# A change to a kernel

A Trainium2 kernel in raw Bass. Each change is traced through the code before it is run; then its result is given, and at the end why.

## The inputs

From the reference program:

~~~python
kernel_name = 'mk_decoder_preln_d2_seqx_r8_962f89'
~~~

The reference program's inputs, by name, type and shape:

~~~text
x: float32 [16, 64, 128]
ctx_1024: float32 [16, 64, 128]
mask_Bx1x1xS2_fk0: float32 [16, 1, 1, 64]
L0_attn_Wq: float32 [128, 128]
L0_attn_Wk: float32 [32, 128]
L0_attn_Wv: float32 [32, 128]
L0_attn_Wp: float32 [128, 128]
L0_attn_q_gain: float32 [16]
L0_xattn_Wq: float32 [128, 128]
L0_xattn_bq: float32 [128]
L0_xattn_Wk: float32 [128, 128]
L0_xattn_bk: float32 [128]
L0_xattn_Wv: float32 [128, 128]
L0_xattn_bv: float32 [128]
L0_xattn_Wo: float32 [128, 128]
L0_xattn_bo: float32 [128]
L0_ffn_gate_w: float32 [128, 8]
L0_ffn_w1: float32 [8, 128, 512]
L0_ffn_w2: float32 [8, 512, 128]
L0_ffn_w3: float32 [8, 128, 512]
L1_attn_Wqk_w: float32 [256, 128]
L1_attn_Wqk_b: float32 [256]
L1_attn_Wv_w: float32 [128, 128]
L1_attn_Wv_b: float32 [128]
L1_attn_Wn_w: float32 [16, 128]
L1_attn_Wn_b: float32 [16]
L1_attn_Wo_w: float32 [128, 128]
L1_attn_Wo_b: float32 [128]
L1_ffn_w1: float32 [128, 512]
L1_ffn_b1: float32 [512]
L1_ffn_w2: float32 [512, 128]
L1_ffn_b2: float32 [128]
~~~

## The kernel

This version passes the check below. Parts that the changes do not touch are left out, as marked.

~~~python
from contextlib import ExitStack
import numpy as np
import concourse.bass as bass
from concourse import mybir
F32 = mybir.dt.float32
BF16 = mybir.dt.bfloat16
I32 = mybir.dt.int32
ALU = mybir.AluOpType
ACT = mybir.ActivationFunctionType
X = mybir.AxisListType.X
P = 128
D = 128
BATCH, SEQ = 16, 64
NT = BATCH * SEQ // P
NQ = NT // 2
H, HD, NG, NR = 16, 8, 4, 4
E, F, FC = 8, 512, 4
# ... lines 18 to 20 left out
GRID256 = 1.5 * 2.0 ** 15
# ... lines 22 to 29 left out
DEEP = 3
# ... lines 31 to 35 left out
UNITS_OF = [(2 * n * P + E * (P - 1)) // P for n in SIZE]
UNITS = sum(UNITS_OF)
UNIT = [(g, j) for g in range(NGRP) for j in range(UNITS_OF[g])]
# ... lines 39 to 45 stand in the diff
    'X': -100, 'Y': 300, 'add': 100, 'again': -30, 'best': -10, 'bias': -30, 'blend0': -10, 'blend1': -30,
    'down': -300, 'exps': 10, 'front': -10, 'gT': -100, 'gTin': -300, 'gadd': -300, 'gains': -100, 'gate': 100,
    'gelu0': -100, 'gelu1': 300, 'gnorm': 30, 'got': 30, 'gpow': 300, 'gstats': 100, 'gu': -30, 'h': 300,
    'ha1': 100, 'home': -30, 'kept': 100, 'lgcopy': 300, 'logits': 300, 'maxT': 30, 'mix': -100, 'mults': -100,
    'near': -10, 'nexp': -300, 'nodes0': 300, 'nodes1': -30, 'norm': 30, 'pT': -10, 'pTin': 30, 'pad': 100,
# ... lines 51 to 57 stand in the diff
    'zout': -100, 'zpow': 300,}
LANDING = {'scat': 3.0, 'gath': 2.8, 'W': 5.0, 'X': 2.6, 'Y': 4.2}
AHEAD = 3
LATENCY = {"tensor": 0.26, "scalar": 0.12, "vector": 0.08, "pool": 0.06, "sp": 0.05}
WARM = 0.18
# ... lines 63 to 68 stand in the diff
    st = {}
    def add(name, i, engine, cost, after, bank=None, emptied_by=()):
        st[name, i] = (engine, cost, [a for a in after if a and a[1] >= 0], bank, emptied_by)
    where = {j: n for n, j in enumerate(JOBS)}
    a_jobs, d_jobs = ([n for n, (L, _) in enumerate(JOBS) if L == k] for k in "AD")
    for n, (L, t) in enumerate(JOBS):
        def before(name, n=n):
            return name, n - DEEP
        A, masked = L == "A", L != "D"
        k = a_jobs.index(n) if A else 0
        x_from = {"A": None, "B": ("update", where["A", t]), "D": ("comb", t)}[L]
# ... lines 80 to 107 stand in the diff
            add("qadd", n, "vector", 0.45, [("maxT", n)])
            add("again", n, "tensor", 1.56 if A else 1.05, [("qadd", n)], "FU", [("exps", n)])
            add("exps", n, "scalar", 1.07, [("again", n), before("values")])
        add("values", n, "tensor", 1.92, [("exps" if masked else "shift", n), L == "D" and ("add", n), A and ("qkvout", n),
# ... lines 112 to 126 stand in the diff
    add("gains", 0, "vector", 0.75, [])
    add("params", 0, "vector", 0.2, [("front", a_jobs[2])])
# ... lines 129 to 135 left out
        add("tnT", i, "tensor", 0.22, [("tn", i)], "Mp", [("tnin", i)])
# ... lines 137 to 175 left out
    for p in range(NQ):
# ... lines 177 to 191 left out
        for k in range(2):
            add(f"zh{k}", p, "tensor", 0.8, [("zTin", p), k == 1 and ("zh0", p)], ("Qp", "Mp")[k], [(f"ha{k}", p)])
# ... lines 194 to 202 stand in the diff
            turn_of[name, i] = name, last[name]
        last[name] = i
    for s in st:
        st[s][2][:] = [a for a in st[s][2] if a in st]
    return st, turn_of
def plan():
    st, turn_of = stages()
    followers, path = {}, {}
    for s, (_, _, after, _, _) in st.items():
# ... lines 212 to 226 left out
    missing = {s: len(st[s][2]) for s in st}
    for s in st:
# ... lines 229 to 235 stand in the diff
            empties.setdefault(r, []).append(s)
    def banks(s):
        return ("FU0", "FU1") if st[s][3] == "FU" else (st[s][3],)
    events = [(t, 1, ()) for t in free_at.values()]
    while events:
        now = min(e[0] for e in events)
# ... lines 242 to 254 left out
        for e in engines:
            can = [s for s in ready[e] if not any(full.get(k) for k in banks(s)) and turn_of.get(s) not in waiting] if free_at[e] <= now else []
            if e == "tensor" and not can and free_at[e] <= now and any(ev[2] for ev in events):
# ... lines 258 to 266 left out
                fill_at = now + PACE
                events.append((free_at[e], 1, ()))
            if can:
                s = max(can, key=lambda c: (urgency[c], c))
                ready[e].remove(s)
                order[e].append(s)
                waiting.discard(s)
# ... lines 274 to 280 stand in the diff
def build(nc, d, out):
    ctx = ExitStack()
    with ctx:
        def sb(name, shape, dt=F32):
            return ctx.enter_context(nc.sbuf_tensor(name, shape, dt))
        def sem(name):
            return ctx.enter_context(nc.semaphore(name))
        def carve(tensor):
            at = [0]
            def take(*shape):
# ... lines 291 to 301 left out
        ident, emask = const(P), const(4)
# ... lines 303 to 307 left out
        param = carve(params_a)
        w_qkv, w_p, gain = param(192), param(D), param(20)
        params = sb("params", [P, d["params"].shape[1]])
        param = carve(params)
        w_out, b_out = {}, {}
        w_q, w_k, w_v, b_q, b_k, b_v = {}, {}, {}, {}, {}, {}
        for L, n in (("B", D), ("D", D + H)):
            w_q[L], w_k[L], w_v[L], w_out[L] = param(2 * P), param(2 * P), param(n), param(D)
# ... lines 316 to 321 stand in the diff
        ones = sb("ones", [P, P])
        ones_b = sb("ones_b", [P, P], BF16)
# ... lines 324 to 328 left out
        alphas = sb("alphas", [P, 4])
        inv_alphas = sb("inv_alphas", [P, 4])
        alpha20 = sb("alpha20", [P, 20])
        cgain, sgain = sb("cgain", [P, 20, HD]), sb("sgain", [P, 20, HD])
        e20, ginv = sb("e20", [P, 20]), sb("ginv", [P, 4, 1])
        mask_row = sb("mask_row", [1, NT * P + P])
        shared = sb("keyT", [P, 8 * NT * P])
        keyT = shared[:, :].rearrange("p (c e n) -> p c e n", c=2, e=4)
        textv = sb("textv", [P, NT, H, AUG])
        stats = sb("stats", [P, NT, 6])
        mv = sb("mv", [P, NT, 2])
        powed = sb("powed", [P, 2, NT])
        rstd = sb("rstd", [P, NT])
# ... lines 342 to 344 left out
        small = sb("small", [P, 4])
        xn = sb("xn", [P, DEEP, D])
        xint = sb("xint", [P, DEEP, D])
        gam = sb("gam", [P, 4, 1])
        xnT = sb("xnT", [P, DEEP, P])
        xintT = sb("xintT", [P, DEEP, P], BF16)
        qkv = sb("qkv", [P, 2, 160])
        vn = sb("vn", [P, DEEP, D + H])
# ... lines 353 to 360 stand in the diff
        vtok = sb("vtok", [P, 4, NG, AUG])
        qT = sb("qT", [P, DEEP, 2, P])
        keys = sb("keys", [P, DEEP, 2, 4, P])
        pT = sb("pT", [P, DEEP, H, 64])
        rden = sb("rden", [P, H])
# ... lines 366 to 372 stand in the diff
        xall = sb("xall", [P, NT, D])
        xallT = sb("xallT", [P, 2, 2, P])
        xg = sb("xg", [P, WB, D])
# ... lines 376 to 397 left out
        mult = by_group("mult", lambda n, _: [P, 2, n], shared=False)
# ... lines 399 to 414 left out
        fo = sb("fo", [P, 2 * D])
# ... lines 416 to 418 left out
        Sp = ctx.enter_context(nc.psum_tensor("Sp", [P, 1024], F32))
        FU = ctx.enter_context(nc.psum_tensor("FU", [P, 2, 512], F32))
        Qp = ctx.enter_context(nc.psum_tensor("Qp", [P, 512], F32))
        Op = ctx.enter_context(nc.psum_tensor("Op", [P, 512], F32))
        Mp = ctx.enter_context(nc.psum_tensor("Mp", [P, 512], F32))
        AC = ctx.enter_context(nc.psum_tensor("AC", [P, 512], F32))
        dma_x, dma_text, dma_const, dma_param_a, dma_param = (sem(n) for n in (
            "x_loaded", "text_loaded", "consts_loaded", "params_a_loaded", "params_loaded"))
        w_loaded, xg_loaded, y_stored = ([sem(f"{n}{i}") for i in range(WB)] for n in ("w_loaded", "xg_loaded", "y_stored"))
# ... lines 428 to 433 left out
        tsum_ready, tnorm_ready, tn_ready = sem("tsum_ready"), sem("tnorm_ready"), sem("tn_ready")
        mask_loaded, tk_mm, tk_in, tv_mm, tv_in = (sem(n) for n in ("mask_loaded", "tk_mm", "tk_in", "tv_mm", "tv_in"))
# ... lines 436 to 442 stand in the diff
        Z = {n: sem("Z_" + n) for n in "b1_ready var_ready rstd_ready xn_ready xT_mm xT_in h_mm h_in node_ready f_ready gelu_ready out_mm fin".split()}
        Z["hq_ready"] = [sem(f"Z_hq_ready{k}") for k in range(2)]
# ... lines 445 to 447 left out
        def nth(n, kinds):
            return sum(k in kinds for k in kind[:n])
# ... lines 450 to 454 left out
        def _(sp):
            sp.dma_start(params_a[:, :], d["params_a"]).then_inc(dma_param_a, 16)
            sp.dma_start(text[:, :, :], d["ctx"].rearrange("(t p) n -> p t n", p=P)).then_inc(dma_text, 16)
            sp.dma_start(params[:, :], d["params"]).then_inc(dma_param, 16)
            sp.dma_start(mask_row[:, :], d["mask"]).then_inc(mask_loaded, 16)
# ... lines 460 to 483 left out
            pieces = dict(W=weights_in, X=rows_in, Y=rows_out)
# ... lines 485 to 492 left out
        def _(pool):
# ... lines 494 to 518 left out
                nc.gpsimd.tensor_tensor(x[:, t, :], x[:, t, :], b_out[kind[n]], ALU.add).then_inc(S["biased"], 1)
# ... lines 520 to 556 left out
            pieces = dict(h=unit_h, bias=add_out_bias, scat=scatter, gath=gather, rstd=rstd_one, rms=rms_power, tnorm=text_norms, prstd=rstd_experts, gpow=powers_match,
# ... lines 558 to 561 left out
        def _(pe):
            mm, tr = nc.tensor.matmul, nc.tensor.transpose
            reader = {}
            def fill(bank, *readers):
                for r in reader.get(bank, ()):
                    pe.wait_ge(*r)
                reader[bank] = readers
# ... lines 569 to 574 left out
            def gate_up(v):
                u, half = divmod(v, 2)
# ... lines 577 to 618 left out
            def project(n):
                L, b = kind[n], n % DEEP
                pe.wait_ge(S["xT_in"], n + 1)
                if L == "A":
                    if n == 0:
                        pe.wait_ge(tern_ready, 1)
# ... lines 625 to 631 stand in the diff
                if L == "D":
                    for c in range(2):
                        ins = mm(Qp[:, 256 + c * P:256 + c * P + P], w_k[L][:, c * P:c * P + P], xnT[:, b, :],
                                 start=True, stop=True)
                ins.then_inc(S["proj_mm"], 1)
            def project_values(n):
                fill("Mp", (S["added"], nth(n, "D") + 1))
                pe.wait_ge(S["xT_in"], n + 1)
# ... lines 640 to 652 stand in the diff
                pe.wait_ge(text_in, i + 1)
                pe.wait_ge(dma_param, 16)
# ... lines 655 to 657 left out
            def turn(n):
                b = n % DEEP
                fill("Qp", (S["took"], n + 1))
                pe.wait_ge(S["rotated"], nth(n, "A") + 1)
# ... lines 662 to 695 left out
            def scores(n):
                L = kind[n]
                fill("Sp", (S["shifted"], n + 1))
# ... lines 699 to 706 stand in the diff
                i = nth(n, "AB")
                fill("Mp", (S["q_shifted"], i + 1))
# ... lines 709 to 712 left out
            def scores_again(n):
# ... lines 714 to 719 left out
                by_key(n, FU, kind[n] != "A").then_inc(S["again_mm"], 1)
            def values(n):
# ... lines 722 to 803 left out
            def turn_last(p):
                pe.wait_ge(Z["xn_ready"], p + 1)
                turn_two(Qp, "Qp", xz, Z["xT_mm"], (Z["xT_in"], p + 1))
            def hidden(k):
                def piece(p):
                    bank, name = ((Qp, "Qp"), (Mp, "Mp"))[k]
                    fill(name, (Z["h_in"], 2 * p + k + 1))
                    pe.wait_ge(Z["xT_in"], p + 1)
# ... lines 812 to 815 left out
                    ins.then_inc(Z["h_mm"], 1)
                return piece
            def last_out(p):
                fill("Mp", (Z["fin"], p + 1))
                for k in range(2):
                    pe.wait_ge(Z["hq_ready"][k], p + 1)
# ... lines 822 to 828 stand in the diff
                        "Op": Op[:, 0:384], "Sp": Sp[:, 0:384]}[SPARE[k]]
                fill(SPARE[k])
                mm(bank, identb[:, :], causal_b[:, :].unsqueeze(1).to_broadcast([P, 6, 64]), start=True, stop=True)
            pieces = dict(keep_warm=keep_warm, xT=turn_x, proj=project, turn=turn, scores=scores, maxT=turn_max,
# ... lines 833 to 839 left out
        def _(act):
            act.dma_start(x[:, :, :], d["x"].rearrange("(t p) n -> p t n", p=P)).then_inc(dma_x, 16)
            act.dma_start(consts[:, :], d["consts"]).then_inc(dma_const, 16)
            def copy(o, i):
                return nc.scalar.activation(o, i, ACT.Copy)
            def copy_two(o, bank):
                return copy(o.rearrange("p t n -> p (t n)"), bank[:, 0:256])
            def unit_out(u):
# ... lines 848 to 851 left out
                copy(uu[:, u % NB, :], FU[:, u % 2, 256:512]).then_inc(C["u_in"], 1)
            def x_turned(n):
                b = n % DEEP
                act.wait_ge(S["xT_mm"], n + 1)
                if n >= DEEP:
# ... lines 857 to 862 stand in the diff
            def qkv_out(n):
                i = nth(n, "A")
                act.wait_ge(S["proj_mm"], n + 1)
                if i >= 2:
# ... lines 867 to 874 stand in the diff
                i = nth(n, "D")
                act.wait_ge(S["added"], i + 1)
                if i >= 4:
                    act.wait_ge(S["normed"], [m for m in range(n) if kind[m] == "D"][i - 4] + 1)
                nc.scalar.activation(nexp[:, i % 4, :], vn[:, n % DEEP, D:D + H], ACT.Exp, scale=-1.0).then_inc(S["n_in"], 1)
            def take(n):
                L, b = kind[n], n % DEEP
                if L == "A":
                    act.wait_ge(S["turn_mm"], nth(n, "A") + 1)
                else:
                    act.wait_ge(S["proj_mm"], n + 1)
                if n >= DEEP:
                    act.wait_ge(S["scores_mm"], n - DEEP + 1)
                    act.wait_ge(S["again_mm"], nth(n - DEEP + 1, "AB"))
                if L == "A":
# ... lines 890 to 892 left out
                    ins.then_inc(S["took"], 1)
                    return
# ... lines 895 to 910 stand in the diff
                i = nth(n, "AB")
                act.wait_ge(S["again_mm"], i + 1)
                if n >= DEEP:
                    act.wait_ge(S["pv_mm"], n - DEEP + 1)
                nc.scalar.activation(pT[:, n % DEEP, :, :].rearrange("p h q -> p (h q)"), FU[:, :, :].rearrange("p c n -> p (c n)"),
                                     ACT.Exp, scale=SCALE).then_inc(S["exps_ready"], 1)
            def y_turned(n):
                b = n % DEEP
                act.wait_ge(S["yT_mm"], n + 1)
                if n >= DEEP:
                    act.wait_ge(S["out_mm"], n - DEEP + 1)
                if kind[n] == "A":
                    nc.scalar.activation(yintT[:, b, :], AC[:, 0:P], ACT.Copy, bias=-MAGIC).then_inc(S["yT_in"], 1)
                else:
                    copy(yT[:, b, :], (AC if OUT_BANK[kind[n]] == "AC" else Op)[:, 0:P]).then_inc(S["yT_in"], 1)
# ... lines 926 to 985 left out
            pieces = dict(xTin=x_turned, qkvout=qkv_out, take=take, exps=exps, nexp=decay, tkin=text_keys_in,
                          yTin=y_turned,
                          textin=text_turned, tnin=tnorm_turned, pTin=quarter_turned, zexp=route_exps,
# ... lines 989 to 993 left out
        def _(dve):
            v = nc.vector
            count = [0]
            def link(ins):
                count[0] += 1
                ins.then_inc(step, 1)
                dve.wait_ge(step, count[0])
            def moments(tiles):
# ... lines 1002 to 1006 left out
                link(ins)
                tt = slice(tiles[0], tiles[-1] + 1)
# ... lines 1009 to 1018 stand in the diff
            for i, (a, b) in enumerate(parts):
                v.tensor_reduce(wabs[:, i:i + 1], w_qkv[:, a:b], X, ALU.add, apply_absolute_value=True)\
                    .then_inc(wabs_ready, 1)
            v.tensor_reduce(wabs[:, 3:4], w_p, X, ALU.add, apply_absolute_value=True).then_inc(wabs_ready, 1)
            def job_stats(n):
                L, t = kind[n], tile[n]
                if L == "B":
                    dve.wait_ge(S["x_updated"], job("A", t) + 1)
                if L == "D":
                    dve.wait_ge(C["x_updated"], t + 1)
# ... lines 1029 to 1050 left out
            def ternary(_):
                for i, (a, b) in enumerate(parts + ((192, 320),)):
                    src = w_qkv[:, a:b] if i < 3 else w_p
# ... lines 1054 to 1056 left out
                v.tensor_scalar(tern[:, :], tq[:, :], MAGIC, None, ALU.subtract).then_inc(tern_ready, 1)
            def gains(_):
# ... lines 1059 to 1066 left out
            def front(n):
                L, t, b = kind[n], tile[n], n % DEEP
                dve.wait_ge(S["rstd_ready"], n + 1)
                if n >= DEEP:
                    dve.wait_ge(S["xT_mm"], n - DEEP + 1)
                if L == "A":
# ... lines 1073 to 1080 stand in the diff
            def rotate_a(n):
                i = nth(n, "A")
                b = i % 2
                dve.wait_ge(S["qkv_in"], i + 1)
                if i:
                    dve.wait_ge(S["rms_ready"], i)
# ... lines 1087 to 1112 stand in the diff
                    dve.wait_ge(S["pv_mm"], n - DEEP + 1)
                    if kind[n - DEEP] == "D":
                        dve.wait_ge(S["n_in"], nth(n - DEEP + 1, "D"))
                v.tensor_tensor(vn[:, n % DEEP, :], Mp[:, 0:D + H], b_v["D"], ALU.add).then_inc(S["added"], 1)
# ... lines 1117 to 1121 left out
            def shift(n):
                dve.wait_ge(S["scores_mm"], n + 1)
                sc = Sp[:, :].rearrange("p (h k) -> p h k", h=H)
                if kind[n] == "D":
                    if n >= DEEP:
                        dve.wait_ge(S["pv_mm"], n - DEEP + 1)
# ... lines 1128 to 1137 left out
            def shift_queries(n):
# ... lines 1139 to 1143 left out
            def norm(n):
                L, b = kind[n], n % DEEP
                dve.wait_ge(S["pv_mm"], n + 1)
                if n >= DEEP:
                    dve.wait_ge(S["yT_mm"], n - DEEP + 1)
                if L == "D":
                    j = nth(n, "D")
                    dve.wait_ge(S["n_in"], j + 1)
                    v.tensor_tensor(y[:, b, :, :], Op[:, 0:D].rearrange("p (h c) -> p h c", c=HD),
                                    nexp[:, j % 4, :].unsqueeze(2).to_broadcast([P, H, HD]), ALU.mult).then_inc(S["normed"], 1)
                    return
                o = Op[:, 0:OW].rearrange("p (h c) -> p h c", c=AUG)
                if n:
                    dve.wait_ge(S["normed"], n)
                link(v.reciprocal(rden[:, :], o[:, :, HD]))
                v.tensor_tensor(y[:, b, :, :], o[:, :, 0:HD], rden[:, :].unsqueeze(2).to_broadcast([P, H, HD]), ALU.mult)\
                    .then_inc(S["normed"], 1)
            def quantise_y(n):
                i, b = nth(n, "A"), n % DEEP
# ... lines 1163 to 1176 stand in the diff
                    v.tensor_tensor(x[:, t, :], x[:, t, :], (AC if OUT_BANK[L] == "AC" else Op)[:, 0:D], ALU.add)\
                        .then_inc(S["x_updated"], 1)
            def two(t0):
                return x[:, t0:t0 + 2, :].rearrange("p t n -> p (t n)")
# ... lines 1181 to 1210 left out
            def table(g):
# ... lines 1212 to 1283 left out
            def nodes(p, k):
# ... lines 1285 to 1289 left out
                v.tensor_scalar(n_, f, MAGIC, MAGIC, ALU.add, ALU.subtract).then_inc(Z["node_ready"], 1)
                dve.wait_ge(Z["node_ready"], 2 * p + k + 1)
                v.scalar_tensor_tensor(f, f, 0.5, n_, ALU.add, ALU.subtract).then_inc(Z["f_ready"], 1)
            def blend(p, k):
                a, b = g0[:, k, :], g1[:, k, :]
                if p:
                    dve.wait_ge(Z["out_mm"], p)
                dve.wait_ge(Z["gelu_ready"], 2 * p + k + 1)
                dve.wait_ge(Z["f_ready"], 2 * p + k + 1)
# ... lines 1299 to 1301 left out
                v.tensor_scalar(hq[:, 2 * k:2 * k + 2, :].rearrange("p c n -> p (c n)"), b, GRID256, GRID256,
                                ALU.add, ALU.subtract).then_inc(Z["hq_ready"][k], 1)
            def finish(p):
# ... lines 1305 to 1314 stand in the diff
                link(v.reciprocal(norms[:, :], norms[:, :]))
            def with_params(_):
                dve.wait_ge(dma_param, 16)
                v.tensor_scalar(b1x[:, :], f_b1, FIX / 64, None, ALU.mult).then_inc(Z["b1_ready"], 1)
# ... lines 1319 to 1324 left out
            def experts_stats(q):
                dve.wait_ge(S["x_updated"], max(job("B", 2 * q), job("B", 2 * q + 1)) + 1)
# ... lines 1327 to 1342 left out
            def match_norm(p):
# ... lines 1344 to 1349 left out
                if p:
                    dve.wait_ge(Z["xT_mm"], p)
# ... lines 1352 to 1356 left out
            def add_rows(p):
                dve.wait_ge(G["got_mm"], p + 1)
                v.tensor_tensor(two(2 * p), two(2 * p), Op[:, 0:256], ALU.add).then_inc(G["x_updated"], 1)
                dve.wait_ge(G["x_updated"], p + 1)
                moments([2 * p, 2 * p + 1]).then_inc(Z["var_ready"], 1)
            def last_norm(p):
                dve.wait_ge(Z["rstd_ready"], p + 1)
                dve.wait_ge(G["xT_mm"], p + 1)
# ... lines 1365 to 1371 stand in the diff
                          home=home_slots, near=near, kept=keep, tern=ternary, gains=gains, tsum=text_sums, mults=mults, gate=gate, comb=combine, gstats=match_stats, gnorm=match_norm,
                          best=best_row, gadd=add_rows, znorm=last_norm, nodes0=lambda p: nodes(p, 0),
                          nodes1=lambda p: nodes(p, 1), blend0=lambda p: blend(p, 0), blend1=lambda p: blend(p, 1),
                          finish=finish)
            for stage, i in order["vector"]:
                pieces[stage](i)
def layout(a):
# ... lines 1379 to 1384 left out
    def slots(m, fill=0.0):
# ... lines 1386 to 1388 left out
    def wide(v, n=P):
        return np.broadcast_to(np.asarray(v, f).reshape(1, -1), (n, np.asarray(v).size))
    eye = np.eye(P, dtype=f)
    at = np.arange(P) % 64
    emask = (np.arange(P)[:, None] // 16 % 4 == np.arange(4)).astype(f)
    keep = np.arange(64)[None, :] <= at[:, None]
    keepT = at[:, None] <= np.arange(64)[None, :]
    inv = f(1.0) / np.power(f(10000.0), np.arange(0, HD, 2, dtype=f) / f(HD)).astype(f)
# ... lines 1397 to 1409 left out
    def column(b, ones=None):
        o = slots(b.reshape(1, -1)).reshape(H, 16)
        if ones:
            o[:, ones[0]] = ones[1]
        return o.reshape(2, P).T
    def split(c):
        return np.stack([np.where(emask[:, e:e + 1] > 0, c, f(0)) for e in range(4)], 2)
    params = [slots(a[n + "Wq"]), slots(a[n + "Wk"]), a[n + "Wv"], a[n + "Wo"]]
    params += [column(a[n + "bq"], (HD, 1.0)), split(column(a[n + "bk"], (AUG, -1.0))), wide(a[n + "bv"]), wide(a[n + "bo"])]
    wqk, bqk = a["L1_attn_Wqk_w"], a["L1_attn_Wqk_b"]
# ... lines 1420 to 1426 stand in the diff
    return {
        "mask": np.concatenate([aug, a["mask_Bx1x1xS2_fk0"].reshape(-1)])[None].astype(f),
# ... lines 1429 to 1449 left out
~~~

## The check

Each version is built for the chip and then run in the instruction-level simulator with its race detector on. The run must end, and the outputs must be finite and agree with the reference within bounds. A version can fail by a data race, a semaphore race, a deadlock, NaN or inf, wrong values, a read of memory that it has not written, or a refusal by the build. The simulator fills memory that was never written with NaN and refuses most reads of bytes that still belong to an earlier tile.

## Change 1, to the kernel above

~~~diff
--- before.py
+++ after.py
@@ -39,7 +39,7 @@
 UNITS_END = [sum(UNITS_OF[:g + 1]) for g in range(NGRP)]
 HALVES = UNITS * 2
 WROW = 3 * F
-WB = 3
+WB = 4
 JOBS = [(j[0], int(j[1])) for j in (
     "A0 A1 A3 A2 A4 B0 B1 B3 B2 A7 A6 A5 B4 B7 B6 B5 D0 D1 D3 D2 D4 D5 D6 D7").split()]
 URGENCY = {
@@ -51,7 +51,7 @@
     'pickT': -10, 'pickin': -300, 'pnorm': 30, 'projv': 300, 'prstd': 10, 'pstats': -30, 'qkvout': 100,
     'rank': 30, 'rms': -100, 'rotA': 100, 'rotB': 10, 'route': -10, 'rstd': 10, 'scat': 10, 'scores': 300,
     'shift': -10, 'sim': 300, 'slots': 10, 'stats': -30, 'table': -100, 'take': -100, 'tern': 10, 'text': 100,
-    'textin': -300, 'tk': 300, 'tkin': -300, 'tn': -300, 'tnT': -300, 'tnin': -30, 'tnorm': 30, 'tnorm2': -300,
+    'textin': -300, 'tk': 300, 'rotM': 10, 'keyd': 100, 'tkin': -300, 'tn': -300, 'tnT': -300, 'tnin': -30, 'tnorm': 30, 'tnorm2': -300,
     'tp0': 30, 'tp1': 10, 'tpin0': -10, 'tpin1': 10, 'turn': -10, 'tv': -300, 'tvin': 10, 'uo': -30,
     'update': 30, 'values': -300, 'xT': 30, 'xTin': -30, 'xgT': -10, 'xgTin': -100, 'yT': 10, 'yTin': 10,
     'yq': -100, 'ysave': -300, 'zT': -30, 'zTin': 300, 'zexp': 10, 'zh0': 10, 'zh1': 300, 'znorm': -100,
@@ -63,6 +63,8 @@
 PACE = 0.42
 REST = 1.5
 SPARE = ("FU0", "FU1", "AC", "Qp", "Mp", "Op", "Sp")
+RELOAD = 1.3
+TABLE = {"exps": 0, "nexp": 0, "zexp": 0, "uo": 0, "gelu0": 1, "gelu1": 1}
 START = {"vector": 10.3, "scalar": 6.0, "tensor": 9.3, "pool": 8.0, "sp": 14.0}
 OUT_BANK = {"A": "AC", "B": "AC", "D": "Op"}
 def stages():
@@ -80,28 +82,31 @@
         if n >= AHEAD:
             add("stats", n, "vector", 0.71, [x_from])
         add("rstd", n, "pool", 0.57, [("stats", n)])
-        add("front", n, "vector", 1.68 if A else 0.38, [("rstd", n), before("xT"), k >= 4 and ("rotB", a_jobs[k - 4])])
+        add("front", n, "vector", 1.3 if A else 0.38, [("rstd", n), before("xT"), k >= 4 and ("rotB", a_jobs[k - 4])])
         add("xT", n, "tensor", 0.1, [("front", n), before("proj"), before("projv")], "Mp", [("xTin", n)])
-        add("xTin", n, "scalar", 0.32, [("xT", n), before("proj"), before("projv")])
+        add("xTin", n, "scalar", 0.52 if A else 0.32, [("xT", n), before("proj"), before("projv")])
         filled = n > 0 and ("turn" if JOBS[n - 1][0] == "A" else "proj", n - 1)
         if A:
             add("proj", n, "tensor", 0.1, [("xTin", n), ("tern", 0), k >= 4 and ("values", a_jobs[k - 4])], "Mp", [("qkvout", n)])
             add("qkvout", n, "scalar", 0.72, [("proj", n), k >= 2 and ("rotB", a_jobs[k - 2])])
             add("rotA", n, "vector", 0.57, [("qkvout", n)])
             add("rms", n, "pool", 3.58, [("rotA", n)])
-            add("rotB", n, "vector", 1.43, [("rms", n), ("gains", 0), k >= 2 and ("turn", a_jobs[k - 2])])
+            add("rotM", n, "vector", 1.02, [("qkvout", n), ("gains", 0), k >= 2 and ("rotB", a_jobs[k - 2])])
+            add("rotB", n, "vector", 0.56, [("rms", n), ("rotM", n), k >= 2 and ("turn", a_jobs[k - 2])])
             add("turn", n, "tensor", 0.35, [("rotB", n), filled], "Qp", [("take", n)])
         else:
             add("bias", n, "pool", 0.45, [("front", n), ("params", 0)])
-            add("proj", n, "tensor", 0.45 if L == "B" else 0.9, [("xTin", n), filled], "Qp", [("take", n)])
+            add("proj", n, "tensor", 0.45 if L == "B" else 0.9, [("xTin", n), filled], "Qp", [("take", n), ("keyd", n)] if L == "D" else [("take", n)])
         if L == "D":
             add("projv", n, "tensor", 0.22, [("proj", n), before("values")], "Mp", [("add", n)])
             add("add", n, "vector", 0.34, [("projv", n)])
             add("nexp", n, "scalar", 0.3, [("add", n), d_jobs.index(n) >= 4 and ("norm", d_jobs[d_jobs.index(n) - 4])])
-        add("take", n, "scalar", {"A": 1.45, "B": 0.66, "D": 3.46}[L],
+        add("take", n, "scalar", {"A": 1.45, "B": 0.66, "D": 1.95}[L],
             [("turn" if A else "proj", n), before("scores"), before("again")])
+        if L == "D":
+            add("keyd", n, "vector", 0.75, [("proj", n), before("scores")])
         add("scores", n, "tensor", {"A": 1.34, "B": 0.8, "D": 1.05}[L],
-            [("take", n), L == "B" and ("tkin", 2 * (t // 4)), L == "B" and ("tkin", 2 * (t // 4) + 1)], "Sp", [("shift", n)])
+            [("take", n), ("keyd", n), *((L == "B" and ("tkin", 4 * (t // 4) + j)) for j in range(4))], "Sp", [("shift", n)])
         add("shift", n, "vector", 1.33 if masked else 1.25, [("scores", n), before("values"), before("maxT")])
         if masked:
             add("maxT", n, "tensor", 0.22, [("shift", n)], "Mp", [("qadd", n)])
@@ -112,15 +117,16 @@
                                           L == "B" and ("tvin", t // 2), before("yT")], "Op", [("norm", n)])
         add("norm", n, "vector", 0.33 if L == "D" else 0.62, [("values", n), before("yT"), L == "D" and ("nexp", n)])
         if A:
-            add("yq", n, "vector", 1.06, [("norm", n)])
+            add("yq", n, "vector", 1.12, [("norm", n)])
         ob = OUT_BANK[L]
         add("yT", n, "tensor", 0.1, [("yq" if A else "norm", n), before("out")], ob, [("yTin", n)])
         add("yTin", n, "scalar", 0.32, [("yT", n), before("out")])
         add("out", n, "tensor", 0.1 if A else 0.22, [("yTin", n)], ob, [("update", n)])
-        add("update", n, "vector", 0.58 if A else 0.33, [("out", n), ("bias", n)])
+        add("update", n, "vector", 0.36 if A else 0.33, [("out", n), ("bias", n)])
     for i in range(4):
-        add("tk", i, "tensor", 1.6, [("textin", i // 2 * 2), ("textin", i // 2 * 2 + 1), ("params", 0)], f"FU{i % 2}", [("tkin", i)])
-        add("tkin", i, "scalar", 2.84, [("tk", i)])
+        add("tk", i, "tensor", 1.6, [("textin", i // 2 * 2), ("textin", i // 2 * 2 + 1), ("params", 0)], "AC", [("tkin", 2 * i), ("tkin", 2 * i + 1)])
+        for j in range(2):
+            add("tkin", 2 * i + j, "scalar", 1.44, [("tk", i)])
         add("tv", i, "tensor", 0.45, [("textin", i), ("params", 0)], "Mp", [("tvin", i)])
         add("tvin", i, "vector", 0.45, [("tv", i)])
     add("tern", 0, "vector", 1.6, [])
@@ -194,9 +200,9 @@
             add(f"ha{k}", p, "scalar", 0.88, [(f"zh{k}", p), (f"nodes{k}", p - 1), *((("again", n) for n in range(len(JOBS))) if p == 0 else ()), k == 1 and ("ha0", p)])
             add(f"nodes{k}", p, "vector", 1.6, [(f"ha{k}", p), (f"blend{k}", p - 1), ("nodes0", p) if k else ("nodes1", p - 1)])
             add(f"blend{k}", p, "vector", 2.5, [(f"gelu{k}", p), ("zout", p - 1)])
-            add(f"gelu{k}", p, "scalar", (1.9, 1.25)[k], [(f"nodes{k}", p), (f"blend{k}", p - 1), ("gelu0", p) if k else ("gelu1", p - 1)])
-        add("zout", p, "tensor", 1.85, [("blend0", p), ("blend1", p)], "Mp", [("finish", p)])
-        add("finish", p, "vector", 1.2, [("zout", p)])
+            add(f"gelu{k}", p, "scalar", 1.27, [(f"nodes{k}", p), (f"blend{k}", p - 1), ("gelu0", p) if k else ("gelu1", p - 1)])
+        add("zout", p, "tensor", 2.1, [("blend0", p), ("blend1", p)], "Mp", [("finish", p)])
+        add("finish", p, "vector", 0.9, [("zout", p)])
     last, turn_of = {}, {}
     for name, i in sorted(st):
         if name in last:
@@ -229,7 +235,7 @@
         if not missing[s]:
             ready[st[s][0]].append(s)
     free_at = dict(START)
-    full, freed, empties, fill_at = {}, {}, {}, 0.0
+    full, freed, empties, fill_at, table = {}, {}, {}, 0.0, 0
     waiting = set(turn_of.values()) | set(turn_of)
     for s, (_, _, _, bank, emptied_by) in st.items():
         for r in emptied_by:
@@ -274,7 +280,9 @@
                 if st[s][3]:
                     for bank in banks(s):
                         full[bank] = len(st[s][4])
-                free_at[e] = now + st[s][1]
+                reload = e == "scalar" and TABLE.get(s[0], table) != table
+                table = TABLE.get(s[0], table) if e == "scalar" else table
+                free_at[e] = now + st[s][1] + RELOAD * reload
                 events += [(free_at[e], 1, ()), (free_at[e] + LATENCY[e] + LANDING.get(s[0], 0.0), 0, s)]
     assert sum(s in st for o in order.values() for s in o) == len(st)
     return order
@@ -316,6 +324,7 @@
             b_q[L], b_k[L], b_v[L], b_out[L] = param(2), param(2, 4), param(n), param(D)
         gate_w = param(E)
         f_w1, f_b1, f_w2, f_b2 = param(F), param(FC), param(FC, D), param(D)
+        bk_upper = param(1)
         wbuf = sb("wbuf", [P, WB, WROW])
         identb = sb("identb", [P, P], BF16)
         causal_b, causalT_b = sb("causal_b", [P, 64], BF16), sb("causalT_b", [P, 64], BF16)
@@ -353,8 +362,8 @@
         sq = sb("sq", [P, 2, 20, HD])
         rr = sb("rr", [P, 20])
         rms = sb("rms", [P, 2, 2, 20])
-        e_of = sb("e_of", [P, 4, 20])
-        qn, m1, m2 = (sb(n, [P, 20, HD]) for n in ("qn", "m1", "m2"))
+        m1, m2 = (sb(n, [P, 20, HD]) for n in ("m1", "m2"))
+        turned = sb("turned", [P, 2, 20, HD])
         gav = sb("gav", [P, 4, 1])
         qkpad = sb("qkpad", [P, 2, 24, 16])
         mpad = sb("mpad", [P, 2, H, 16])
@@ -366,7 +375,7 @@
         nexp = sb("nexp", [P, 4, H])
         y = sb("y", [P, DEEP, H, HD])
         yint = sb("yint", [P, DEEP, D])
-        ygam = sb("ygam", [P, DEEP, 1])
+        ygam, yscale = sb("ygam", [P, DEEP, 1]), sb("yscale", [P, DEEP, 1])
         yT = sb("yT", [P, DEEP, P])
         yintT = sb("yintT", [P, DEEP, P], BF16)
         qt = sb("qt", [P, D])
@@ -436,7 +445,7 @@
         text_mm, text_in, tn_mm, tn_in = sem("text_mm"), sem("text_in"), sem("tn_mm"), sem("tn_in")
         S = {n: sem("S_" + n) for n in (
             "var_ready rstd_ready xn_ready xT_mm xT_in proj_mm projv_mm turn_mm took scores_mm shifted maxT_mm q_shifted again_mm "
-            "exps_ready pv_mm normed quantised yT_mm yT_in out_mm x_updated biased qkv_in rms_ready rms_in rotated added n_in").split()}
+            "exps_ready pv_mm normed quantised yT_mm yT_in out_mm x_updated biased qkv_in rms_ready rms_in rotated added n_in gav_ready mixed keyed").split()}
         C = {n: sem("C_" + n) for n in "var_ready rstd_ready xn_ready xT_mm xT_in logits_mm lg_in hot_ready rank_mm rank_took slot_ready "
              "tab_ready home_ready z_ready zexp_ready mult_ready xgT_mm xgT_in gu_mm u_in gated h_ready down_mm y_saved x_updated".split()}
         G = {n: sem("G_" + n) for n in "var_ready powers_ready xn_ready xT_mm xT_in sim_mm pick_ready pickT_mm pickT_in got_mm x_updated".split()}
@@ -625,7 +634,10 @@
                     fill("Mp", (S["qkv_in"], nth(n, "A") + 1))
                     mm(Mp[:, 0:192], xintT[:, b, :], tern[:, 0:192], start=True, stop=True).then_inc(S["proj_mm"], 1)
                     return
-                fill("Qp", (S["took"], n + 1))
+                if L == "D":
+                    fill("Qp", (S["took"], n + 1), (S["keyed"], nth(n, "D") + 1))
+                else:
+                    fill("Qp", (S["took"], n + 1))
                 pe.wait_ge(dma_param, 16)
                 for c in range(2):
                     ins = mm(Qp[:, c * P:c * P + P], w_q[L][:, c * P:c * P + P], xnT[:, b, :], start=True, stop=True)
@@ -640,13 +652,13 @@
                 mm(Mp[:, 0:D + H], xnT[:, n % DEEP, :], w_v["D"], start=True, stop=True).then_inc(S["projv_mm"], 1)
             def text_keys(i):
                 half, c = divmod(i, 2)
-                fill(f"FU{c}", (tk_in, i + 1))
+                fill("AC", (tk_in, 2 * i + 2))
                 pe.wait_ge(text_in, 2 * half + 2)
                 pe.wait_ge(dma_param, 16)
                 pe.wait_ge(mask_loaded, 16)
-                mm(FU[:, c, :], w_k["B"][:, c * P:c * P + P],
+                mm(AC[:, :], w_k["B"][:, c * P:c * P + P],
                    textT[:, 4 * half:4 * half + 4, :].rearrange("p t n -> p (t n)"), start=True, stop=False)
-                mm(FU[:, c, :], mask_row[0:1, 0:P], mask_row[0:1, P + 512 * half:P + 512 * half + 512], start=False, stop=True)\
+                mm(AC[:, :], mask_row[0:1, 0:P], mask_row[0:1, P + 512 * half:P + 512 * half + 512], start=False, stop=True)\
                     .then_inc(tk_mm, 1)
             def text_values(i):
                 fill("Mp", (tv_in, i + 1))
@@ -699,8 +711,10 @@
                 if L == "A":
                     masked_out(Sp2, causal_b)
                 pe.wait_ge(S["took"], n + 1)
+                if L == "D":
+                    pe.wait_ge(S["keyed"], nth(n, "D") + 1)
                 if L == "B":
-                    pe.wait_ge(tk_in, 2 * (tile[n] // 4) + 2)
+                    pe.wait_ge(tk_in, 4 * (tile[n] // 4) + 4)
                 ins = by_key(n, Sp2, True) if L == "D" else by_query(n, L != "A")
                 ins.then_inc(S["scores_mm"], 1)
             def turn_max(n):
@@ -822,7 +836,8 @@
                 for i in range(2):
                     for c in range(FC):
                         ins = mm(Mp[:, P * i:P * i + P], hq[:, c, P * i:P * i + P], f_w2[:, c, :],
-                                 start=(c == 0), stop=(c == FC - 1))
+                                 start=(c == 0), stop=False)
+                    ins = mm(Mp[:, P * i:P * i + P], ones[0:1, :], f_b2[0:1, :], start=False, stop=True)
                 ins.then_inc(Z["out_mm"], 1)
             def keep_warm(k):
                 bank = {"FU0": FU[:, 0, 0:384], "FU1": FU[:, 1, 0:384], "AC": AC[:, 0:384], "Qp": Qp[:, 0:384], "Mp": Mp[:, 0:384],
@@ -857,6 +872,8 @@
                     act.wait_ge(S["proj_mm"], n - DEEP + 1)
                     act.wait_ge(S["projv_mm"], nth(n - DEEP + 1, "D"))
                 if kind[n] == "A":
+                    i = nth(n, "A") % 4
+                    nc.scalar.activation(gav[:, i, :], gam[:, i, :], ACT.Copy, scale=alphas[:, 2:3]).then_inc(S["gav_ready"], 1)
                     nc.scalar.activation(xintT[:, b, :], Mp[:, 0:P], ACT.Copy, bias=-MAGIC).then_inc(S["xT_in"], 1)
                 else:
                     copy(xnT[:, b, :], Mp[:, 0:P]).then_inc(S["xT_in"], 1)
@@ -867,8 +884,9 @@
                     act.wait_ge(S["rotated"], i - 1)
                 if i >= 4:
                     act.wait_ge(S["pv_mm"], [m for m in range(n) if kind[m] == "A"][i - 4] + 1)
-                nc.scalar.activation(sq[:, i % 2, :, :].rearrange("p s c -> p (s c)"), Mp[:, 0:160], ACT.Square)
-                copy(qkv[:, i % 2, :], Mp[:, 0:160])
+                act.wait_ge(S["gav_ready"], i + 1)
+                nc.scalar.activation(sq[:, i % 2, :, :].rearrange("p s c -> p (s c)"), Mp[:, 0:160], ACT.Square, scale=gam[:, i % 4, :])
+                nc.scalar.activation(qkv[:, i % 2, :], Mp[:, 0:160], ACT.Copy, scale=gam[:, i % 4, :])
                 nc.scalar.activation(vtok[:, i % 4, :, 0:HD], Mp[:, 160:192].rearrange("p (g c) -> p g c", c=HD), ACT.Copy,
                                      scale=gav[:, i % 4, :]).then_inc(S["qkv_in"], 1)
             def decay(n):
@@ -895,16 +913,15 @@
                 for c in range(2):
                     ins = nc.scalar.activation(qT[:, b, c, :], Qp[:, c * P:c * P + P], ACT.Identity, bias=b_q[L][:, c:c + 1])
                 if L == "D":
-                    for c in range(2):
-                        for e in range(4):
-                            ins = nc.scalar.activation(keys[:, b, c, e, :], Qp[:, 256 + c * P:256 + c * P + P], ACT.Identity,
-                                                       bias=b_k[L][:, c, e:e + 1], scale=emask[:, e:e + 1])
+                    for e in range(4):
+                        ins = nc.scalar.activation(keys[:, b, 0, e, :], Qp[:, 256:384], ACT.Identity,
+                                                   bias=b_k[L][:, 0, e:e + 1], scale=emask[:, e:e + 1])
                 ins.then_inc(S["took"], 1)
-            def text_keys_in(i):
-                half, c = divmod(i, 2)
-                act.wait_ge(tk_mm, i + 1)
-                for e in range(4):
-                    ins = nc.scalar.activation(keyT[:, c, e, 512 * half:512 * half + 512], FU[:, c, :], ACT.Identity,
+            def text_keys_in(j):
+                half, c = divmod(j // 2, 2)
+                act.wait_ge(tk_mm, j // 2 + 1)
+                for e in (2 * (j % 2), 2 * (j % 2) + 1):
+                    ins = nc.scalar.activation(keyT[:, c, e, 512 * half:512 * half + 512], AC[:, :], ACT.Identity,
                                                bias=b_k["B"][:, c, e:e + 1], scale=emask[:, e:e + 1])
                 ins.then_inc(tk_in, 1)
             def exps(n):
@@ -1009,10 +1026,12 @@
                 return v.tensor_scalar(powed[:, 0, tt], mv[:, tt, 1], LN_EPS, None, ALU.add)
             def normalise(o, t):
                 return v.tensor_scalar(o, x[:, t, :], mv[:, t, 0:1], rstd[:, t:t + 1], ALU.subtract, ALU.mult)
-            def quantise(src, g, inv, o):
+            def quantise(src, g, inv, o, scaled=None):
                 link(v.tensor_reduce(small[:, 0:1], src, X, ALU.max, apply_absolute_value=True))
                 link(v.tensor_scalar(g, small[:, 0:1], 1e-8, 1.0 / 127.0, ALU.max, ALU.mult))
                 link(v.reciprocal(inv, g))
+                if scaled is not None:
+                    v.tensor_tensor(scaled, g, alphas[:, 3:4], ALU.mult)
                 return v.tensor_scalar(o, src, inv, MAGIC, ALU.mult, ALU.add)
             dve.wait_ge(dma_param_a, 16)
             parts = ((0, 128), (128, 160), (160, 192))
@@ -1073,8 +1092,6 @@
                     link(normalise(xn[:, b, :], t))
                     i = nth(n, "A") % 4
                     ins = quantise(xn[:, b, :], gam[:, i, :], ginv[:, i, :], xint[:, b, :])
-                    v.tensor_tensor(gav[:, i, :], gam[:, i, :], alphas[:, 2:3], ALU.mult)
-                    ins = v.tensor_scalar(e_of[:, i, :], e20[:, :], ginv[:, i, :], ginv[:, i, :], ALU.mult, ALU.mult)
                     ins.then_inc(S["xn_ready"], 1)
                 else:
                     normalise(xn[:, b, :], t).then_inc(S["xn_ready"], 1)
@@ -1087,26 +1104,40 @@
                 if i >= 2:
                     dve.wait_ge(S["rms_in"], i - 1)
                 link(v.tensor_reduce(rr[:, :], sq[:, b, :, :], X, ALU.add))
-                v.scalar_tensor_tensor(rms[:, b, 0, :], rr[:, :], 1.0 / HD, e_of[:, i % 4, :], ALU.mult, ALU.add)\
+                v.scalar_tensor_tensor(rms[:, b, 0, :], rr[:, :], 1.0 / HD, e20[:, :], ALU.mult, ALU.add)\
                     .then_inc(S["rms_ready"], 1)
+            def rotate_m(n):
+                i = nth(n, "A")
+                b = i % 2
+                dve.wait_ge(S["qkv_in"], i + 1)
+                if i:
+                    dve.wait_ge(S["mixed"], i)
+                if i >= 2:
+                    dve.wait_ge(S["rotated"], i - 1)
+                qk = qkv[:, b, :].rearrange("p (s c) -> p s c", c=HD)
+                v.tensor_tensor(m1[:, :, :], qk, cgain[:, :, :], ALU.mult)
+                swapped = qk.rearrange("p s (u c) -> p s u c", u=2)[:, :, ::-1, :]
+                link(v.tensor_tensor(m2[:, :, :].rearrange("p s (u c) -> p s u c", u=2), swapped,
+                                     sgain[:, :, :].rearrange("p s (u c) -> p s u c", u=2), ALU.mult))
+                v.tensor_tensor(turned[:, b, :, :], m1[:, :, :], m2[:, :, :], ALU.add).then_inc(S["mixed"], 1)
             def rotate_b(n):
                 i = nth(n, "A")
                 b = i % 2
                 dve.wait_ge(S["rms_in"], i + 1)
-                if i:
-                    dve.wait_ge(S["rotated"], i)
-                qk = qkv[:, b, :].rearrange("p (s c) -> p s c", c=HD)
-                link(v.tensor_tensor(qn[:, :, :], qk, rms[:, b, 1, :].unsqueeze(2).to_broadcast([P, 20, HD]), ALU.mult))
+                dve.wait_ge(S["mixed"], i + 1)
                 if i >= 2:
                     dve.wait_ge(S["turn_mm"], i - 1)
-                v.tensor_tensor(m1[:, :, :], qn[:, :, :], cgain[:, :, :], ALU.mult)
-                swapped = qn[:, :, :].rearrange("p s (u c) -> p s u c", u=2)[:, :, ::-1, :]
-                link(v.tensor_tensor(m2[:, :, :].rearrange("p s (u c) -> p s u c", u=2), swapped,
-                                     sgain[:, :, :].rearrange("p s (u c) -> p s u c", u=2), ALU.mult))
-                v.tensor_tensor(qkpad[:, b, 0:16, 0:HD], m1[:, 0:16, :], m2[:, 0:16, :], ALU.add)
+                inverse = rms[:, b, 1, :].unsqueeze(2)
+                v.tensor_tensor(qkpad[:, b, 0:16, 0:HD], turned[:, b, 0:16, :], inverse[:, 0:16, :].to_broadcast([P, 16, HD]), ALU.mult)
                 v.tensor_tensor(qkpad[:, b, 16:24, 0:HD].rearrange("p (u g) c -> p u g c", u=2),
-                                m1[:, 16:20, :].unsqueeze(1).to_broadcast([P, 2, NG, HD]),
-                                m2[:, 16:20, :].unsqueeze(1).to_broadcast([P, 2, NG, HD]), ALU.add).then_inc(S["rotated"], 1)
+                                turned[:, b, 16:20, :].unsqueeze(1).to_broadcast([P, 2, NG, HD]),
+                                inverse[:, 16:20, :].unsqueeze(1).to_broadcast([P, 2, NG, HD]), ALU.mult).then_inc(S["rotated"], 1)
+            def upper_keys(n):
+                dve.wait_ge(S["proj_mm"], n + 1)
+                if n >= DEEP:
+                    dve.wait_ge(S["scores_mm"], n - DEEP + 1)
+                v.scalar_tensor_tensor(keys[:, n % DEEP, 1, :, :], Qp[:, 384:512].unsqueeze(1).to_broadcast([P, 4, P]), bk_upper,
+                                       emask.unsqueeze(2).to_broadcast([P, 4, P]), ALU.add, ALU.mult).then_inc(S["keyed"], 1)
             def add_bias(n):
                 dve.wait_ge(S["projv_mm"], nth(n, "D") + 1)
                 if n >= DEEP:
@@ -1163,14 +1194,13 @@
                 dve.wait_ge(S["normed"], n + 1)
                 if i:
                     dve.wait_ge(S["quantised"], i)
-                quantise(y[:, b, :, :].rearrange("p h c -> p (h c)"), ygam[:, b, :], small[:, 1:2], yint[:, b, :])\
+                quantise(y[:, b, :, :].rearrange("p h c -> p (h c)"), ygam[:, b, :], small[:, 1:2], yint[:, b, :], yscale[:, b, :])\
                     .then_inc(S["quantised"], 1)
             def update(n):
                 L, t, b = kind[n], tile[n], n % DEEP
                 dve.wait_ge(S["out_mm"], n + 1)
                 if L == "A":
-                    link(v.tensor_tensor(small[:, 3:4], ygam[:, b, :], alphas[:, 3:4], ALU.mult))
-                    v.scalar_tensor_tensor(x[:, t, :], AC[:, 0:D], small[:, 3:4], x[:, t, :], ALU.mult, ALU.add)\
+                    v.scalar_tensor_tensor(x[:, t, :], AC[:, 0:D], yscale[:, b, :], x[:, t, :], ALU.mult, ALU.add)\
                         .then_inc(S["x_updated"], 1)
                 else:
                     dve.wait_ge(S["biased"], nth(n, "BD") + 1)
@@ -1305,10 +1335,8 @@
                 dve.wait_ge(Z["out_mm"], p + 1)
                 if p:
                     dve.wait_ge(Z["fin"], p)
-                link(v.tensor_tensor(fo[:, :].rearrange("p (t n) -> p t n", t=2), Mp[:, 0:256].rearrange("p (t n) -> p t n", t=2),
-                                     f_b2.unsqueeze(1).to_broadcast([P, 2, D]), ALU.add))
-                link(v.tensor_scalar(fo[:, :], fo[:, :], GRID256, None, ALU.add))
-                v.scalar_tensor_tensor(two(2 * p), fo[:, :], GRID256, two(2 * p), ALU.subtract, ALU.add).then_inc(Z["fin"], 1)
+                link(v.tensor_scalar(fo[:, :], Mp[:, 0:256], GRID256, GRID256, ALU.add, ALU.subtract))
+                v.tensor_tensor(two(2 * p), two(2 * p), fo[:, :], ALU.add).then_inc(Z["fin"], 1)
             def text_inverse(_):
                 dve.wait_ge(tnorm_ready, 1)
                 link(v.tensor_scalar(norms[:, :], norms[:, :], 1e-12, None, ALU.max))
@@ -1365,7 +1393,7 @@
                 for i in range(2):
                     ins = normalise(xz[:, i, :], 2 * p + i)
                 ins.then_inc(Z["xn_ready"], 1)
-            pieces = dict(stats=job_stats, front=front, rotA=rotate_a, rotB=rotate_b, add=add_bias, shift=shift, qadd=shift_queries,
+            pieces = dict(stats=job_stats, front=front, rotA=rotate_a, rotM=rotate_m, rotB=rotate_b, add=add_bias, keyd=upper_keys, shift=shift, qadd=shift_queries,
                           tvin=text_values_in,
                           norm=norm, update=update, tnorm2=text_inverse, params=with_params,
                           tn=text_normalised, pstats=experts_stats, pnorm=experts_norm, lgcopy=logits_out, route=route, slots=slots, table=table, yq=quantise_y,
@@ -1420,7 +1448,7 @@
     params += [slots(wqk[:D].T), slots(wqk[D:].T), a["L1_attn_Wv_w"].T, a["L1_attn_Wn_w"].T, a["L1_attn_Wo_w"].T]
     params += [column(bqk[:D]), split(column(bqk[D:])), wide(a["L1_attn_Wv_b"]), wide(a["L1_attn_Wn_b"]), wide(a["L1_attn_Wo_b"])]
     params += [a["L0_ffn_gate_w"], a["L1_ffn_w1"],
-               a["L1_ffn_b1"].reshape(FC, P).T, a["L1_ffn_w2"].reshape(FC, P, D).transpose(1, 0, 2), wide(a["L1_ffn_b2"])]
+               a["L1_ffn_b1"].reshape(FC, P).T, a["L1_ffn_w2"].reshape(FC, P, D).transpose(1, 0, 2), wide(a["L1_ffn_b2"]), column(bqk[D:])[:, 1:2]]
     def side_by_side(parts):
         return np.ascontiguousarray(np.concatenate([np.asarray(i).reshape(P, -1) for i in parts], 1).astype(f, copy=False))
     aug = np.where(np.arange(P) % 16 == HD, f(-1e9 / np.float64(SCALE)), f(0))
~~~

### Trace

1. The hunks in order.
- `WB` 3 to 4: `wbuf`, `xg`, the `w_loaded`, `xg_loaded`, `y_stored` lists.
- `URGENCY`, `RELOAD`, `TABLE`, costs: schedule only.
- `stages`: new `rotM`, `keyd`; `Qp` of a D job emptied by `take` and `keyd`; `tk` moves to `AC`; `tkin` goes from 4 to 8 stages.
- `bk_upper`, `turned`, `yscale`; semaphores `gav_ready`, `mixed`, `keyed`.
- `project`, `scores`: waits on `keyed`; `tk_in` count.
- `text_keys`: `FU` to `AC`.
- `last_out`: bias matmul into `Mp`.
- `x_turned`: `gav` moves to ScalarE. `qkv_out`: scale by `gam`.
- `take`: writes only `keys[:, b, 0]`. `text_keys_in`: two `e` per call.
- `quantise`, `update`: `yscale`. `front`: loses `gav`, `e_of`.
- `rotate_a`, `rotate_m`, `rotate_b`, `upper_keys`, `finish`, `layout`.

2. `take` and `upper_keys` on `Qp`. `Qp` is [P, 512] fp32, 2048 bytes per partition, one bank. For D0 (n=16), `project` increments `proj_mm` to 17. ScalarE in `take(16)` waits `proj_mm` >= 17, `scores_mm` >= 14, `again_mm` >= `nth(14, "AB")` = 14, then reads `Qp[:, 0:256]` and `Qp[:, 256:384]`. VectorE in `upper_keys(16)` waits `proj_mm` >= 17 and `scores_mm` >= 14, then reads `Qp[:, 384:512]`. Both cover all 128 partitions, so all four quadrants. D7 (n=23) waits for 24 and 21 on both sides.

Does anything order the two readers? `upper_keys` does not wait on `took`, and `take` does not wait on `keyed`. In `stages`, `keyd` follows only `("proj", n)` and `before("scores")`. An indirect chain would need an earlier VectorE wait implying `took` >= n+1. Such a wait comes through `scores(n)`, which itself waits `keyed`, or through a later `fill("Qp")`, which waits `keyed` too. The reverse chain through those TensorE pieces, which wait `keyed`, is closed off the same way, since they also need `took`. `projv(n)` follows `proj(n)` on `Mp` and waits on neither. The Trainium skill, "PSUM — Partial Sum Buffer", states that two engines on one bank and quadrant collide, a ScalarE read with a VectorE read included, even on disjoint columns. The two reads are unordered on every schedule, for all eight D jobs.

3. `keyed` counts. D0 increments to 1, `nth(16, "D") + 1` = 1; D7 gives 8. `turn_of` chains stages of one name in index order. The overwrite of `keys[:, n % 3, 1]` is held by `scores_mm` >= n-2. For n=16..18 the previous jobs of the slot are B jobs, which do not use `keys`. The last A job is n=11, and `take(14)` already waited for its `again_mm`, ahead of `scores(14)`. `take(16)` waited `again_mm` >= 14; for `upper_keys(16)`, slot 1's last A user is n=10, whose `again` is waited in `take(13)`, before `scores_mm` reaches 14. Values: (k + bk)·emask equals emask·k + `split(bk)` for a 0/1 mask. `param(1)` and the `layout` column both come last.

4. `text_keys` on `AC`. i=0: readers `tk_in` >= 2, met by j=0,1, each waiting `tk_mm` >= 1. i=3: `tk_in` >= 8, with j=6,7 waiting `tk_mm` >= 4. j=5 gives half 1, c 0, e 2,3. `scores` waits `tk_in` >= 4 for tiles 0..3 (half 0) and 8 for tiles 4..7. `fill` waits the previous `AC` readers, and only ScalarE reads here, so the counts agree.

5. `gav` on ScalarE. `x_turned(n)` waits `xT_mm` >= n+1, which follows `xn_ready`. That increment now sits on the last `tensor_scalar` of `quantise`, behind the `link` on the `gam` write, so the read of `gam` is ordered. `alphas` is read here before `tern_ready` is waited by anyone on this path. The lines writing `alphas` are left out, so its order against n=0 is not decided here. The overwrite of `gav[:, i % 4]` at the fifth A job (n=4) faces the read in `qkv_out(0)`. `stages` puts `front(4)` behind `rotB(0)` on VectorE, which waits `rms_in`, following `rms_ready` and `qkv_in` >= 1. `act.wait_ge(S["gav_ready"], i + 1)` orders the read after the write.

6. `gam` read in `qkv_out`. It is written before `xT_mm`; the next write of the slot is in `front` four A jobs later, behind the same `rotB`. Values: `rr` now carries gam², so `e20` replaces `e20·ginv²`. The quotient gam·qk / sqrt(gam²·mean + e20) equals the old one.

7. `rotate_m`, `rotate_b`. i=0: waits `qkv_in` >= 1, writes `m1`, `m2`, links on `m2`, writes `turned[:, 0]`, `mixed` = 1. i=1 waits `mixed` >= 1 before reusing `m1`, `m2`. i=2 waits `rotated` >= 1 before reusing `turned[:, 0]`. i=7 waits 8, 7, 6. `qkv_out` waits `rotated` >= i-1, and `rotate_b` now waits `mixed` >= i+1, so the `qkv` slot is free. `cgain`, `sgain` come from `gains`, placed earlier on VectorE by `("gains", 0)`. `rotate_a` now reads `e20` without `("gains", 0)` in its stage list, and `front` had none either; the writer of `e20` is left out. The scale is per group of 8, so it commutes with the swap inside the group.

8. `yscale`. It is written in `quantise` after the link on `g`, just before the instruction carrying `quantised`. `update(n)` waits `out_mm`, which follows `quantised` through `yT`. The slot's next write is `yq(n+3)` against the read in `update(n)`, both VectorE. `ygam` was read in `update` under the same reuse, then with a `link`. Now the read carries `x_updated`, and `quantise_y` shows no wait on it. No printed stage edge orders `update(n)` before `yq(n+3)`; `yT(n+3)` on `AC` does so only afterwards. This is a possible hazard that depends on the planned order.

9. `last_out`, `finish`. Tile 0 runs c=0 with `start=True`, three more, then the K=1 bias matmul. Tile 1's start clears the bank's bits after tile 0 is complete, and the data stays. `ones[0:1, :]` and `f_b2[0:1, :]` are fp32 in SBUF on partition 0. `f_b2` is in `params`, loaded before `f_w2` is used. `finish` rounds sum plus bias to the grid and adds it, as before, with `link` before `fo` is read.

10. `WB` = 4. `wbuf` grows by 1536·4 = 6144 bytes per partition and `xg` by 512; the total cannot be formed from the printed lines. Semaphores grow by six. The slot arithmetic for `w_loaded` and `xg_loaded` is left out.

11. Weighing. Step 2 is certain on every schedule: ScalarE and VectorE read bank `Qp` with no semaphore chain between them, from D0 on. The `alphas` read in step 5 and the `yscale` reuse in step 8 are only possible, and would be data races as well. Space in step 10 is undecided. Values agree wherever traced. The forecast is a PSUM bank conflict on `Qp` between `take` and `upper_keys`.

Verdict before the run: it fails with a data race (chance of passing: 22 in 100).

### Result

The version failed with a data race.

~~~text
PsumBankConflict: PSUM bank conflict (core 0): DVE READ(Qp) and the earlier Activation READ(Qp) both use PSUM bank 4, partitions 0-31, and nothing orders them: the earlier instruction is Activation instruction #285 and engine DVE is only synchronized with Activation instructions through #282.
Prior Instruction I-5919 : ACT Activation wait:S[S_again_mm]>=14 out=[dt.float32@qT_set+256:[[768, 128], [1, 128]]] in=[dt.float32@Qp_set:[[512, 128], [1, 128]], dt.float32@params_set+1818:[[3265, 128], [1, 1]], 1, 0] func=ActivationFunctionType.Identity 
Current Instruction I-7420 : DVE TensorScalarPtr wait:S[S_scores_mm]>=14 out=[dt.float32@keys_set+1536:[[3072, 128], [1, 512]]] in=[dt.float32@Qp_set+384:[[512, 128], [0, 4], [1, 128]], dt.float32@params_set+3264:[[3265, 128], [1, 1]], dt.float32@consts_set+128:[[916, 128], [1, 4], [0, 128]]] op0=AluOpType.add reverse0=False op1=AluOpType.mult reverse1=False apply_transpose=False is_tensor_scalar_addr=False is_scalar_tensor_tensor=True is_tensor_tensor_scan=False negate_second_output=False  update:S[S_keyed]++1
~~~

## Trying a fix

Step 2 found this fault. Activation #285 is `take(16)`, reading `Qp[:, 0:128]`; the DVE instruction is `upper_keys(16)`, writing `keys` at 1024 + 512 = 1536. DVE knows Activation only through #282. It needs `took` >= n + 1, with a matching `stages` edge.

~~~diff
--- before.py
+++ after.py
@@ -105,5 +105,5 @@
             [("turn" if A else "proj", n), before("scores"), before("again")])
         if L == "D":
-            add("keyd", n, "vector", 0.75, [("proj", n), before("scores")])
+            add("keyd", n, "vector", 0.75, [("take", n), before("scores")])
         add("scores", n, "tensor", {"A": 1.34, "B": 0.8, "D": 1.05}[L],
             [("take", n), ("keyd", n), *((L == "B" and ("tkin", 4 * (t // 4) + j)) for j in range(4))], "Sp", [("shift", n)])
@@ -1135,4 +1135,5 @@
             def upper_keys(n):
                 dve.wait_ge(S["proj_mm"], n + 1)
+                dve.wait_ge(S["took"], n + 1)
                 if n >= DEEP:
                     dve.wait_ge(S["scores_mm"], n - DEEP + 1)
~~~

`took` is raised by the last activation of `take(n)`, so every ScalarE read of `Qp` ends before the VectorE read, for all eight D jobs. `take` never waits on `keyed`, and the planner now places `keyd` after `take`, so no cycle should arise. The schedule moves, and the later stages, `last_out` and `finish` among them, may still hide a fault. The early A jobs appear to have passed already. Chance of passing: 82 in 100.

The patched version passed the check.

The patched version passed, so the run bears out that `took` closes the conflict on `Qp`; it was not run on a chip. The patch cures the fault: `upper_keys(n)` now starts only after the last read of `take(n)`, and the `stages` edge plans it there. It gives up the overlap of those two pieces within a D job, while the split of `keys` between the engines stays. No run tested the wait and the edge apart, so neither is proven alone.

## Why change 1 failed

The rule is in the Trainium skill, "PSUM — Partial Sum Buffer": two engines on one bank and quadrant collide, read against read and on disjoint columns included. By that page a chip raises an error when the reads overlap in time, and the colliding reads mostly return wrong data (not run).

Before the change `take` wrote both halves of `keys`, so a D job's `Qp` had ScalarE as its one reader.

The trace in hindsight. Step 2 decided it, naming D0 (n=16), `scores_mm` >= 14 and `again_mm` >= 14, as the message prints.

Step 2 claims too much in "The two reads are unordered on every schedule, for all eight D jobs", and so does step 11 in "certain on every schedule". A VectorE piece that depends on ScalarE work queued after `take(n)`, such as `update(n-1)` through `yTin(n-1)`, would order the two reads if the plan put it ahead of `upper_keys(n)`. The failing run shows one unordered pair, at D0. The six semaphores of step 10 recount as 3 + 3.

Steps 5, 7 and 10 rested on left-out lines. The runs show that the build had space. The `alphas` read, the `e20` read and the `yscale` reuse stand unchanged in the patched version, which passed the check; on a chip, not run.

Step 8 is too wide in "The slot's next write is `yq(n+3)`". Only A jobs run `yq`, so that holds for n=0 and n=1 alone; the slots of n=2, 3 and 4 are next written at n=11, 9 and 10. Step 11 calls that reuse a data race. Both pieces run on VectorE, so a plan that put the later `yq` ahead of `update(n)` would hand `update(n)` the scale of another job, which is wrong values whatever the waits.

To carry over. When the evacuation of a PSUM tensor is split between ScalarE and VectorE, check whether both parts lie in one 2 KiB bank and quadrant; disjoint columns and read-only access do not separate them, so semaphore waits, direct or through other engines, must order them, or they must use different banks or quadrants.
